# A change to a kernel

A Trainium2 kernel in raw Bass. Each change is traced through the code before it is run; then its result is given, and at the end why.

## The inputs

The reference program's inputs, by name, type and shape:

~~~text
L0_attn_a_x: float32 [4, 1024, 256]
L0_attn_a_w_qkv: float32 [256, 768]
L0_attn_a_w_out: float32 [256, 256]
L0_attn_b_W_k: float32 [256, 256]
L0_attn_b_W_v: float32 [256, 256]
L0_attn_b_W_q: float32 [256, 256]
L0_ffn_router_w: float32 [8, 256]
L0_ffn_router_bias: float32 [8]
L0_ffn_sw1: float32 [256, 512]
L0_ffn_sw3: float32 [256, 512]
L0_ffn_sw2: float32 [512, 256]
L0_ffn_ew1: float32 [8, 256, 256]
L0_ffn_ew2: float32 [8, 256, 256]
L1_attn_a_w_qkv: float32 [256, 768]
L1_attn_a_b_qkv: float32 [768]
L1_attn_a_w_out: float32 [256, 256]
L1_attn_a_b_out: float32 [256]
L1_attn_b_qkv_w: float32 [768, 256]
L1_attn_b_proj_w: float32 [256, 256]
L1_attn_b_proj_b: float32 [256]
L1_attn_b_kernel_q: float32 [4]
L1_attn_b_kernel_k: float32 [4]
L1_attn_b_kernel_v: float32 [4]
L1_attn_b_gamma_freq: float32 [256]
L1_attn_b_theta_freq: float32 [1]
L1_attn_b_phase: float32 [256]
L1_ffn_n1_w: float32 [256]
L1_ffn_qkv_w: float32 [768, 256]
L1_ffn_o_w: float32 [256, 256]
L1_ffn_n2_w: float32 [256]
L1_ffn_gate_w: float32 [8, 256]
L1_ffn_up_w: float32 [1024, 256]
L1_ffn_down_w: float32 [256, 1024]
~~~

## The kernel

This version passes the check below. Parts that the changes do not touch are left out, as marked.

~~~python
import concourse.bass as bass
from concourse import mybir
from contextlib import ExitStack
from math import erf, exp, pi, sqrt
F32 = mybir.dt.float32
BF16 = mybir.dt.bfloat16
U32 = mybir.dt.uint32
ALU = mybir.AluOpType
ACT = mybir.ActivationFunctionType
AX = mybir.AxisListType
P = 128
B, S, D = 4, 1024, 256
NT = B * S // P
TB = S // P
# ... lines 15 to 1033 left out
def live(h):
    return 0 <= h < HEADS
# ... lines 1036 to 1045 left out
def softmax_heads(core, name, qk_dram, v_dram, o_dram, *, causal):
# ... lines 1047 to 1051 left out
    with Stage(core, name) as st:
# ... lines 1053 to 1093 left out
        NCH = len(chunks)
        assert NMAX == 3 * NCH and [len(w) for w in by_width] == [2, 2, 2, 6]
# ... lines 1096 to 1114 left out
        def _(sp):
# ... lines 1116 to 1140 left out
            def emit(s, at):
                if s >= 1 and s + 2 < NQ:
                    coming = at(lambda s: s + 2)
                    sp.wait_ge(pt_used, at(lambda s: s * NCH))
# ... lines 1145 to 1168 left out
        def _(pe):
# ... lines 1170 to 1195 left out
            def transposed(s, at, j, p):
# ... lines 1197 to 1201 left out
                if s > 0 or j > 0:
                    pe.wait_ge(pt_full, at(lambda s: s * 2 * NCH + 2 * j + p - 1))
# ... lines 1204 to 1213 left out
            def values(s, at, back, j):
# ... lines 1215 to 1218 left out
                pe.wait_ge(pt_full, at(lambda s: (s - back) * 2 * NCH + 2 * j + 2))
                for h in range(4):
                    last = nc.tensor.matmul(ov[32 * h:32 * h + VW, (q % 4) * P:(q % 4 + nb) * P],
                                            v[:, (s - back) % RING, h, kb * VW:(kb + 1) * VW],
                                            pt[:, j % PT, h, 0:nb * P],
                                            start=j in (0, SECOND), stop=j in (SECOND - 1, NCH - 1))
# ... lines 1225 to 1227 left out
            def emit(s, at):
# ... lines 1229 to 1232 left out
                for j in range(NCH):
# ... lines 1234 to 1240 left out
                    if j < 2 and s >= 1:
                        values(s, at, 1, j - 2 + NCH)
# ... lines 1243 to 1246 left out
        def _(act):
# ... lines 1248 to 1256 left out
            def out(s, at, back, second):
                act.wait_ge(pt_used, at(lambda s: (s - back) * NCH + (NCH if second else SECOND)))
# ... lines 1259 to 1264 left out
            def emit(s, at):
                def exponentials(j, p):
                    act.wait_ge(sct_full, at(lambda s: s * 2 * NCH + 2 * j + p + 1))
                    if p == 0 and (s > 0 or j >= PT):
                        act.wait_ge(pt_used, at(lambda s: s * NCH + j + 1 - PT))
# ... lines 1270 to 1276 left out
                for j in range(NCH):
# ... lines 1278 to 1434 left out
BUSY = TB - 1
def sampled(t):
    return 0, t * P, t
def topk_heads(core, name, qk_dram, v_dram, o_dram, tables):
# ... lines 1439 to 1443 left out
    with Stage(core, name) as st:
# ... lines 1445 to 1450 left out
        cut = st.sb("cut", [P, 2, OFF[TB]], BF16)
# ... lines 1452 to 1464 left out
        tab = st.sb("tab", [P, 4, BUSY])
        half = st.sb("half", [P, BUSY])
        slope = st.sb("slope", [P, 4, BUSY])
        far_off, move, part_of = (st.sb(n, [P, BUSY]) for n in ("far_off", "move", "part_of"))
        above = st.sb("above", [P, OFF[TB] - P], BF16)
        signs = st.sb("signs", [P, OFF[TB] - P], BF16)
        stats = st.sb("stats", [P, 4, BUSY, 6])
        at_now = st.sb("at_now", [P, 4, 2, BUSY])
        bracket = st.sb("bracket", [P, 4, 2, 2, BUSY])
        reach = st.sb("reach", [P, 4, 2, 2, BUSY])
        signed = st.sb("signed", [P, 4, BUSY])
        count = st.sb("count", [P, BUSY])
        below = st.sb("below", [P, 4, BUSY, 9])
        rank = st.sb("rank", [P, 9])
        hit = st.sb("hit", [P, BUSY, 9])
        side = st.sb("side", [P, 2, 1, BUSY])
        diff = st.sb("diff", [P, 2, 2, BUSY])
        gap = st.sb("gap", [P, 2, BUSY])
        step = st.sb("step", [P, 2, BUSY])
        far = st.sb("far", [P, BUSY])
# ... lines 1485 to 1503 left out
        for s in range(HEADS + 3):
            fills += [("tile", s, t) for t in range(TB) if live(s)]
            if live(s - 3):
                fills += [("rest", s - 3, 0), ("rest", s - 3, 1), ("bad", s - 3)]
                fills += [("rest", s - 3, i) for i in range(2, BUSY)]
# ... lines 1509 to 1513 left out
        NCH = len(groups)
# ... lines 1515 to 1525 left out
        for s in range(TOTAL):
            sct_fills += [("rows", s - 3, k) for k in range(3) if live(s - 3)]
            sct_fills += [("chunk", s - 4, j) for j in range(NCH) if live(s - 4)]
        sct_place = {f: n for n, f in enumerate(sct_fills)}
        @block.sync
        def _(sp):
# ... lines 1532 to 1536 left out
            def emit(s, at):
                if live(s - 3):
                    old = at(lambda s: s - 3)
                    if live(s - 4):
                        sp.wait_ge(pt_used, at(lambda s: ONE + 3 + (s - 4) * NCH))
# ... lines 1542 to 1544 left out
                if live(s + 2):
                    coming = at(lambda s: s + 2)
                    if live(s):
# ... lines 1548 to 1551 left out
                if live(s - 4):
# ... lines 1553 to 1561 left out
                if live(s - 2):
# ... lines 1563 to 1566 left out
                sp.sem_inc(sem, ONE)
            load(0, qa[:, 0, :], 0, qa_in[0])
            load(1, ka[:, 0, :], 0, qa_in[0])
            load(0, qa[:, 1, :], 1, qa_in[1])
            load(1, ka[:, 1, :], 1, qa_in[1])
            slots_of(sp, LEAD, UNROLL, LOOPED, TOTAL, emit)
            for i in range(2):
                sp.wait_ge(o_out[i], ONE + 8 * 16 * (HEADS // 2))
        @block.tensor
        def _(pe):
            pe.sem_inc(pt_used, ONE + 3)
            pe.wait_ge(ones_set, 1)
            pe.wait_ge(consts_set, 2)
            def emit(s, at):
                def score_matmuls(n, q, k, t, more):
                    w, diag = (t + 1) * P, t * P
                    for lo in range(0, w, 512):
                        hi = min(w, lo + 512)
                        has = lo <= diag < hi
                        last = nc.tensor.matmul(sc[:, n % 2, lo:hi], q[:, t * P:(t + 1) * P], k[:, lo:hi],
                                                start=True, stop=not has and not more)
                        if has:
                            last = nc.tensor.matmul(sc[:, n % 2, diag:diag + P], core.ident_bf[:], core.above[:],
                                                    start=False, stop=not more)
                        if more:
                            last = nc.tensor.matmul(sc[:, n % 2, lo:hi], gone[:], above[:, OFF[t] - P + lo:OFF[t] - P + hi],
                                                    start=False, stop=True)
                    return last
                def score_tile(t):
                    if t == 0:
                        pe.wait_ge(qa_in[s % 2], at(lambda s: (s // 2 + 1) * 12 * 16))
                    pe.wait_ge(sc_free, at(lambda s: ONE + place["tile", s, t]))
                    score_matmuls(place["tile", s, t], qa[:, s % 2], ka[:, s % 2], t, False).then_inc(sc_full, 1)
                def rest(i):
                    h2, t = (s - 3) % 2, i + 1
                    if i == 0:
                        pe.wait_ge(qb_in[h2], at(lambda s: ((s - 3) // 2 + 1) * 12 * 16))
                    pe.wait_ge(sc_free, at(lambda s: ONE + place["rest", s - 3, i]))
                    pe.wait_ge(above_full, at(lambda s: (s - 3) * BUSY + i + 1))
                    score_matmuls(place["rest", s - 3, i], qb[0:QK_ROWS, h2], kb[0:QK_ROWS, h2], t, True).then_inc(sc_full, 1)
                def count_bad():
                    n = place["bad", s - 3]
                    pe.wait_ge(sc_free, at(lambda s: ONE + place["bad", s - 3]))
                    pe.wait_ge(bad_full, at(lambda s: s - 2))
                    nc.tensor.matmul(sc[0:1, n % 2, 0:TB], ones_col[:], bad[:], start=True, stop=True).then_inc(sc_full, 1)
                def rows(k):
                    n = sct_place["rows", s - 3, k]
                    if k == 0:
                        pe.wait_ge(mpart_full, at(lambda s: s - 2))
                    pe.wait_ge(sct_done, at(lambda s: ONE + sct_place["rows", s - 3, k]))
                    for i, t in enumerate(row_tiles[k]):
                        last = nc.tensor.matmul(sct[96:128, n % SCT, i * P:(i + 1) * P], mpart[:, (s - 3) % 2, t, :],
                                                core.ident_bf[:], start=True, stop=True)
                    last.then_inc(sct_full, 1)
                def transposed(j):
                    h2, n = (s - 4) % 2, sct_place["chunk", s - 4, j]
                    if j == 0:
                        pe.wait_ge(cut_full, at(lambda s: (s - 3) * TB))
                    pe.wait_ge(sct_done, at(lambda s: ONE + sct_place["chunk", s - 4, j]))
                    col = 0
                    for k, t0, m in groups[j]:
                        nc.tensor.matmul(sct[:, n % SCT, col:col + m * P], kb[:, h2, k * P:(k + 1) * P],
                                         qb[:, h2, t0 * P:(t0 + m) * P], start=col == 0, stop=False)
                        col += m * P
                    for i, (k, t) in enumerate(blocks[j]):
                        block_out = sct[:, n % SCT, i * P:(i + 1) * P]
                        if k == t == 0:
                            nc.tensor.matmul(block_out, core.ident_bf[:], core.below[:], start=False, stop=False)
                        last = nc.tensor.matmul(block_out, cut[:, h2, OFF[t] + k * P:OFF[t] + (k + 1) * P], drop[:],
                                                start=False, stop=i == 3)
                    last.then_inc(sct_full, 1)
                def values(j):
                    h2 = (s - 4) % 2
                    if j == 0:
                        pe.wait_ge(v_in[h2], at(lambda s: ((s - 4) // 2 + 1) * 16))
                        pe.wait_ge(o_done, at(lambda s: ONE + s - 4))
                    pe.wait_ge(sct_done, at(lambda s: ONE + 2 + sct_place["chunk", s - 4, j] + 1))
                    for i, (k, t) in enumerate(blocks[j]):
                        last = nc.tensor.matmul(ov[32 * (t % 4):32 * (t % 4) + VW, h2, t // 4, :],
                                                v[:, h2, k * VW:(k + 1) * VW],
# ... lines 1647 to 1664 stand in the diff
                    values(NCH - 2)
                    values(NCH - 1)
                if live(s - 3):
                    count_bad()
                    for i in range(2, BUSY):
                        rest(i)
            slots_of(pe, LEAD, UNROLL, LOOPED, TOTAL, emit)
        @block.scalar
        def _(act):
            act.sem_inc(sct_done, ONE + 2)
            act.sem_inc(o_done, ONE + 1)
            def emit(s, at):
                def counts(r, h, head):
                    def tile(i):
                        if i == 0:
                            act.drain()
                            act.wait_ge(guessed[r], at(lambda s: head(s) + 1))
                        t = i + 1
                        last = nc.scalar.activation(signs[:, OFF[t] - P:OFF[t + 1] - P], scores[:, h % 4, OFF[t]:OFF[t + 1]],
                                                    ACT.Sign, bias=at_now[:, h % 4, 0, i:i + 1], scale=-1.0,
                                                    accum_out=signed[:, h % 4, i:i + 1])
                        if i == BUSY - 1:
                            last.then_inc(counted[r], 1)
                    return [(tile, i) for i in range(BUSY)] if live(h) else []
                def rows(k):
                    n, w = sct_place["rows", s - 3, k], len(row_tiles[k]) * P
                    lo = row_tiles[k][0] * P
                    act.wait_ge(sct_full, at(lambda s: sct_place["rows", s - 3, k] + 1))
                    nc.scalar.activation(qb[QK_ROWS:KM, (s - 3) % 2, lo:lo + w], sct[96:99, n % SCT, 0:w],
                                         ACT.Copy).then_inc(sct_done, 1)
                def exponentials(j):
                    n = sct_place["chunk", s - 4, j]
                    act.wait_ge(sct_full, at(lambda s: sct_place["chunk", s - 4, j] + 1))
                    act.wait_ge(pt_used, at(lambda s: ONE + (s - 4) * NCH + j))
                    nc.scalar.activation(pt[:, ((s - 4) * NCH + j) % PT, :], sct[:, n % SCT, :], ACT.Exp).then_inc(sct_done, 1)
                def heads_out():
                    act.wait_ge(pt_used, at(lambda s: ONE + 3 + (s - 3) * NCH))
                    act.wait_ge(o_out[s % 2], at(lambda s: ONE + (s // 2 - 2) * 8 * 16))
                    nc.scalar.activation(o[:, s % 2], ov[:, s % 2], ACT.Copy).then_inc(o_done, 1)
# ... lines 1704 to 1718 stand in the diff
                    heads_out()
                run(c1[2:])
                run(counts(3, s - 2, lambda s: s - 2))
            slots_of(act, LEAD, UNROLL, LOOPED, TOTAL, emit)
        @block.gpsimd
        def _(pool):
            g = nc.gpsimd
            g.memset(minus_one[:], -1.0)
            g.memset(half[:], 0.5)
            for i, sign in enumerate((-1.0, 1.0)):
                g.memset(reach[:, :, i, 1, :], sign * 2 * SPAN)
            g.memset(ones_col[:], 1.0)
            g.memset(mpart[:], 0.0)
            pool.drain()
            g.memset(kb[QK_ROWS:KM, :, :], 1.0)
            pool.drain()
            for t in (gone, drop):
                g.memset(t[:], 0.0).then_inc(consts_zero, 1)
            pool.drain().then_inc(ones_set, 1)
            pool.wait_ge(consts_zero, 2)
            for t, value in ((gone, GONE), (drop, NEG)):
                g.affine_select(out=t[:], in_=t[:], compare_op=ALU.not_equal, fill=value, base=0,
                                pattern=[[-1, P]], channel_multiplier=1).then_inc(consts_set, 1)
            pool.wait_ge(tab_in, 32)
            WINDOW = (2 * (HI - AIM) + 0.5) ** 2
            def emit(s, at):
                at_step = at
                def correct(r, h, head):
                    if not live(h):
                        return
                    h4 = h % 4
                    now, br = at_now[:, h4], bracket[:, h4]
                    at, off = now[:, 0, :], now[:, 1, :]
                    both = now.rearrange("p (a b) t -> p a b t", a=1).to_broadcast([P, 2, 2, BUSY])
                    sides = side[:].to_broadcast([P, 2, 2, BUSY])
                    low, high = (ALU.is_gt, ALU.is_le) if r == 0 else (ALU.is_le, ALU.is_gt)
                    pool.wait_ge(counted[r], at_step(lambda s: head(s) + 1))
                    g.tensor_tensor(off, signed[:, h4, :], tab[:, 2, :], ALU.add)
                    pool.drain()
                    g.tensor_scalar(side[:, 0, 0, :], off, 0.0, None, low)
                    g.tensor_scalar(side[:, 1, 0, :], off, 0.0, None, high)
                    g.tensor_tensor(far_off[:], off, off, ALU.mult)
                    if r == 0:
                        g.tensor_tensor(move[:], off, slope[:, h4, :], ALU.mult)
                        pool.drain()
                        g.tensor_tensor(diff[:], reach[:, h4], sides, ALU.mult)
                        g.tensor_scalar(far_off[:], far_off[:], WINDOW, None, ALU.is_gt)
                        pool.drain()
                        g.tensor_tensor(br, both, diff[:], ALU.add)
                        g.tensor_tensor(move[:], move[:], far_off[:], ALU.mult)
                        pool.drain()
                        g.tensor_tensor(at, at, move[:], ALU.add).then_inc(guessed[1], 1)
                        return
                    g.tensor_tensor(diff[:], both, br, ALU.subtract)
                    pool.drain()
                    g.tensor_tensor(diff[:], diff[:], sides, ALU.mult)
                    g.tensor_scalar(far_off[:], far_off[:], WINDOW, None, ALU.is_gt)
                    pool.drain()
                    g.tensor_tensor(br, br, diff[:], ALU.add)
                    pool.drain()
                    g.tensor_tensor(gap[:], br[:, 0], br[:, 1], ALU.subtract)
                    g.tensor_tensor(move[:], br[:, 0, 0, :], at, ALU.subtract)
                    pool.drain()
                    g.tensor_tensor(part_of[:], gap[:, 1, :], minus_one[:, 0:BUSY], ALU.pow)
                    g.tensor_tensor(gap[:, 0, :], gap[:, 0, :], far_off[:], ALU.mult)
                    g.tensor_tensor(move[:], move[:], far_off[:], ALU.mult)
                    pool.drain()
                    g.tensor_tensor(gap[:, 0, :], gap[:, 0, :], br[:, 0, 1, :], ALU.mult)
                    g.tensor_tensor(move[:], at, move[:], ALU.add)
                    pool.drain()
                    g.tensor_tensor(part_of[:], part_of[:], gap[:, 0, :], ALU.mult)
                    pool.drain()
                    if r == ROUNDS - 1:
                        g.tensor_tensor(below[:, h4, :, 8], move[:], part_of[:], ALU.subtract).then_inc(guessed[r + 1], 1)
                    else:
                        g.tensor_tensor(at, move[:], part_of[:], ALU.subtract).then_inc(guessed[r + 1], 1)
                def guess():
                    pool.wait_ge(head_full, at(lambda s: s + 1))
                    h4 = s % 4
                    now, part = at_now[:, h4], stats[:, s % 4]
# ... lines 1799 to 1814 left out
                def split_maxima():
                    cols = [mpart[:, s % 2, :, i] for i in range(3)]
                    if live(s - 4):
# ... lines 1818 to 1828 left out
                if live(s):
                    guess()
                if live(s - 2):
# ... lines 1832 to 1837 left out
        def _(dve):
            dve.sem_inc(sc_free, ONE + 1)
            def emit(s, at):
                if live(s):
# ... lines 1842 to 1849 left out
                    for i in range(BUSY):
# ... lines 1851 to 1853 left out
                if not live(s - 3):
# ... lines 1855 to 1870 left out
                for i in range(BUSY):
# ... lines 1872 to 1881 left out
                nc.vector.tensor_scalar(bad[:, 0:BUSY], far[:], (HI - AIM + 0.25) ** 2, 0.0, ALU.is_gt, ALU.add,
                                        accum_out=bad[:, BUSY:TB])
                first_tile_max(1)
                dve.drain().then_inc(bad_full, 1)
                for i in range(BUSY):
# ... lines 1887 to 1903 left out
                rank_b = rank[:].rearrange("p (t r) -> p t r", t=1).to_broadcast([P, BUSY, 9])
                count_b = count[:].rearrange("p (t r) -> p t r", r=1).to_broadcast([P, BUSY, 9])
# ... lines 1906 to 1911 left out
                any_bad = dve.value_load(bad_head[0:1, BUSY:TB], min_val=0, max_val=P * BUSY)
# ... lines 1913 to 2143 left out
def shape_tables(np):
# ... lines 2145 to 2162 left out
    tabs = np.zeros((4, P, BUSY), np.float32)
# ... lines 2164 to 2197 left out
def kernel(**inputs):
    import numpy as np
    import concourse.bacc as bacc
    from concourse.bass_utils import run_bass_kernel_spmd as run
# ... lines 2202 to 2207 left out
    r = run(nc, [{f"in_{k}": v for k, v in arrays.items()}], core_ids=[0])
    return r.results[0]["out"].reshape(B, S, D)
~~~

## The check

Each version is built for the chip and then run in the instruction-level simulator with its race detector on. The run must end, and the outputs must be finite and agree with the reference within bounds. A version can fail by a data race, a semaphore race, a deadlock, NaN or inf, wrong values, a read of memory that it has not written, or a refusal by the build. The simulator fills memory that was never written with NaN and refuses most reads of bytes that still belong to an earlier tile.

## Change 1, to the kernel above

~~~diff
--- before.py
+++ after.py
@@ -1647,18 +1647,17 @@
                                                 pt[:, ((s - 4) * NCH + j) % PT, i * P:(i + 1) * P],
                                                 start=first[t % 4] == (j, i), stop=last_of[t % 4] == (j, i))
                     last.then_inc(pt_used, 1)
-                if live(s):
-                    for t in range(TB):
-                        score_tile(t)
                 if live(s - 3):
                     for k in range(3):
                         rows(k)
                 for j in range(NCH):
+                    if live(s) and j < TB:
+                        score_tile(j)
                     if live(s - 4):
                         transposed(j)
                         if j >= 2:
                             values(j - 2)
-                    if live(s - 3) and j == 5:
+                    if live(s - 3) and j == NCH - 1:
                         rest(0)
                         rest(1)
                 if live(s - 4):
@@ -1704,15 +1703,15 @@
                 def run(steps):
                     for f, i in steps:
                         f(i)
-                run(counts(0, s - 1, lambda s: s - 1))
                 if live(s - 3):
                     for k in range(3):
                         rows(k)
-                c2 = counts(2, s - 2, lambda s: s - 2)
+                c0 = counts(0, s - 1, lambda s: s - 1)
                 for j in range(NCH):
                     if live(s - 4):
                         exponentials(j)
-                    run(c2[j * BUSY // NCH:(j + 1) * BUSY // NCH])
+                    run(c0[j * BUSY // NCH:(j + 1) * BUSY // NCH])
+                run(counts(2, s - 2, lambda s: s - 2))
                 c1 = counts(1, s - 1, lambda s: s - 1)
                 run(c1[:2])
                 if live(s - 4):
~~~

### Trace

1. The hunks in order.
   - PE, hunk 1: the block `score_tile(0..7)` leaves the front of the slot. `rows(k)` becomes first, and `score_tile(j)` runs inside the chunk loop for `j < TB`, ahead of `transposed(j)`. `rest(0)` and `rest(1)` move from `j == 5` to `j == NCH - 1`. Touched: `sc`, `sct`, `qb`, `above`, `sc_free`, `sc_full`, `sct_done`, `sct_full`.
   - ACT, hunk 2: `counts(0, s-1)` leaves the front and is sliced between the exponentials. `counts(2, s-2)` moves from the slices to after the loop. Touched: `signs`, `signed`, `guessed[0]`, `guessed[2]`, `counted`.

2. Is every tile still issued? `transposed` uses four blocks a chunk (`stop=i == 3`), and the causal 8 by 8 grid has 36 blocks, so NCH = 9. Tiles 0..7 go at j = 0..7, and j = 8 has none. With TB = 8, `j < TB` covers all of them. The code around the loop is not conditional on `live(s - 4)`, so the first slots, with no chunks, still issue eight tiles.

3. Does the issue order still match `place`? The fills of a slot are tile 0..7, rest 0, rest 1, bad, rest 2..6. PE now issues tiles at j = 0..7, rest 0 and 1 at j = 8, then `count_bad()` and rest 2..6 after the loop. That is the same sequence. Had `j == 5` stayed, rest 0 would have preceded tile 6; `j == NCH - 1` closes this. The `sct` order is rows 0..2, then chunks 0..8, as in `sct_fills`, on both PE and ACT.

4. Slices of c0 on ACT: bounds j*7//9 for j = 0..9 are 0,0,1,2,3,3,4,5,6,7. All seven steps run once, in order. The first, with `act.drain()` and the wait on `guessed[0]`, falls at j = 1; the last, at j = 8, increments `counted[0]`. `c1` and `counts(3)` keep their places, so the order of rounds on ACT stays 0, 2, 1, 3.

5. Does interleaving tiles with chunks make a cycle? Take slot s = 6. Tile 7 of head 6 comes after `transposed(6)` and `values(4)`, and `values(4)` needs `exponentials(4)` of head 2. On ACT that exponential follows c0 steps 0..2 for head 5, which wait for `guessed[0]` >= 6. That is the guess of head 5, made in slot 5 from `head_full` >= 6. It needs the tiles of head 5, not of head 6. No edge returns to slot 6 here.

6. What if Pool runs `guess()` of slot 6 before correcting round 0 of head 5? That guess needs all tiles of head 6, which need the exponentials up to 4. The exponentials wait on no correction of slot 6, since only `c1` waits on `guessed[1]`, and `c1` comes after the loop. Had c1 been sliced instead, this would be a cycle. `counts(2, s - 2)` waits on `guessed[2]` for head 4, made by a round-1 correction in slot 5.

7. `rows` first: `mpart_full` >= s-2 covers head s-3. In `split_maxima` the buffer index `s % 2` together with `live(s - 4)` fits head s-2 in slot s, so head s-3 is finished in slot s-1. The body is left out. Nothing printed makes slot s-1's Pool depend on tiles of slot s. `sct_done` >= ONE + place starts from ONE + 2, so row n needs n-2 completions, all earlier on ACT.

8. Can `qb[QK_ROWS:KM]` be overwritten too early now that rows run sooner? In slot s ACT writes half (s-3)%2, last read by `transposed` of head s-5 in slot s-1. ACT waits for `sct_full` of this row fill. PE issued it after those transposes, and matmuls complete in program order by the Trainium skill's TensorE page, so the reads are over. `transposed` of head s-4 reads rows written in slot s-1. Its `sct_done` wait covers all but the two preceding fills, so those rows are in.

9. PSUM banks. `sc` is 2 x 1024 fp32, two banks a slot, guarded by `sc_free` with one fill in reserve; tile n needs fill n-2 released by VectorE. `sct` reuse is guarded by `sct_done`. `ov` holds both heads in one bank, so could `heads_out` of slot s-1 meet `values(0)` of slot s? `values(0)` waits for `exponentials(0)` of slot s, which follows that copy on ACT's strict FIFO. So its `sct_done` count implies the copy has ended. This chain is intact.

10. ACT buffers. c0 uses `signed[(s-1)%4]`, c2 `signed[(s-2)%4]`: distinct. `signs` is only written on the printed lines. `scores[(s-2)%4]` is overwritten by head s+2 in slot s+2, after round 3 of head s-2, which already stood at the end of slot s. Delaying c2 does not stretch the longest lifetime.

11. `rest(0)` later: `above` for head s-3 comes before the wait `above_full`; its producer is mostly left out, as are VectorE's tile lines. In the fill order VectorE takes tiles 6 and 7 before rest 0. `values(7)` and `values(8)` follow rest 1, which needs VectorE to release tile 7. No printed VectorE wait needs those values.

12. SP. Head s-3's load comes first, waiting on `pt_used` for head s-5, complete in slot s-1. The wait guarding `coming` (lines 1548 to 1551) is left out; if it waits for tile 7 of slot s, that tile still does not need a load issued after it, provided `v` of head s-4 was loaded in an earlier slot. The `v` load line is unseen. Output stores need `o_done` at the slot's end.

13. No new operand shape appears, so nothing new arises for the build's operand rules. The riskiest new dependence is the tiles of head s standing behind exponentials that stand behind c0. It closes at `act.wait_ge(guessed[r], at(lambda s: head(s) + 1))` with head s-1, satisfied from slot s-1. The remaining doubt is in unseen SP and VectorE waits. The forecast is a pass.

Verdict before the run: it passes the check (chance of passing: 77 in 100).

### Result

The version passed the check. It also gave the right result on a Trainium2 chip.

## Why change 1 passed

A near version deadlocked:

~~~text
DeadlockException: Deadlock detected!
simulate(): machine quiescent with 22 timeline(s) still parked — deadlock:
  core 0 I-19534: parked on SemWait { wait: SyncWait { sync_type: semaphore, id: 171, ant_name: Some("attn_b_heads_sc_full"), wait_mode: sem_ge_imm, wait_value: Some(32), wait_reg: None }, receive_overhead_ns: 0 }
  core 0 I-20444: parked on SemWait { wait: SyncWait { sync_type: semaphore, id: 172, ant_name: Some("attn_b_heads_sc_free"), wait_mode: sem_ge_imm, wait_value: Some(33), wait_reg: None }, receive_overhead_ns: 12 }
[cut]
~~~

From that version to this one:

~~~diff
--- before.py
+++ after.py
@@ -1658,5 +1658,5 @@
                         if j >= 2:
                             values(j - 2)
-                    if live(s - 3) and j == 5:
+                    if live(s - 3) and j == NCH - 1:
                         rest(0)
                         rest(1)
~~~

The easiest place to break is the order in which PE issues the `sc` fills. The code numbers them in `fills`: tiles 0 to 7, then rest 0 and 1, `bad`, rest 2 to 6. `rest(0)` waits `sc_free` >= `ONE + place["rest", s - 3, i]`; since `sc_free` starts at `ONE + 1`, every fill up to tile 6 must first be released. The tiles now go out one per `j`, 0 to 7, so `j == NCH - 1`, with NCH = 9 (36 causal blocks, four a chunk), puts the rests after tile 7.

The near version kept `j == 5`. In slot 3, the first with `live(s - 3)`, tiles hold places 24 to 31 and rest 0 holds 32. After tile 5 only 30 fills were issued, and PE then waited for tile 6's release, while tile 6 stood behind it on the same queue. The message shows this: `sc_free` parked at 33, which is place 32 if ONE is 1 (its value is not printed), and `sc_full` parked at 32, above the 30 issued. The second is likely SP; its wait line is left out. In the kernel before the change `j == 5` was safe because all eight `score_tile(t)` calls preceded the loop. The rule comes from the code; the message confirms it.

The trace in hindsight. Step 3 decided it: "Had `j == 5` stayed, rest 0 would have preceded tile 6", which is the near version's deadlock. The slice bounds in step 4 recount correctly, as do the waits in steps 7 to 9. Steps 11 and 12 rested on VectorE and SP lines left out, and step 7 partly on the unseen body of `split_maxima`. The simulator pass settles that those waits close no cycle in this run, and the separate chip run gave the right result. The cycle that step 6 supposes for a sliced c1 is not run.

To carry over. When producer calls move into a loop and share a counted ring with other fills, check that the issue order still equals the order used to number the places. With one fill in reserve, as here, a fill issued two or more places early waits for a release that stands behind it on the same queue.
